# A change to a kernel

A Trainium2 kernel in raw Bass. Each change is traced through the code before it is run; then its result is given, and at the end why.

## The inputs

From the reference program:

~~~python
kernel_name = 'mk_perceiver_d4_seqx_r4_e7b688'
~~~

The reference program's inputs, by name, type and shape:

~~~text
x: float32 [32, 32, 256]
ctx_1024: float32 [32, 257, 256]
mask_BxS2_ff1: float32 [32, 257]
L0_xattn_wq: float32 [256, 256]
L0_xattn_wk: float32 [256, 256]
L0_xattn_wv: float32 [256, 256]
L0_xattn_ln_gamma: float32 [256]
L0_xattn_ln_beta: float32 [256]
L0_xattn_dense_w: float32 [256, 256]
L0_xattn_dense_b: float32 [256]
L0_attn_W_Q: float32 [256, 256]
L0_attn_W_K: float32 [256, 256]
L0_attn_W_V: float32 [256, 256]
L0_attn_W_O: float32 [256, 256]
L0_ffn_scale: float32 [256]
L0_ffn_centroids: float32 [8, 256]
L0_ffn_up_w: float32 [8, 256, 1024]
L0_ffn_down_w: float32 [8, 512, 256]
L1_xattn_ln_g: float32 [256]
L1_xattn_ln_b: float32 [256]
L1_xattn_cln_g: float32 [256]
L1_xattn_cln_b: float32 [256]
L1_xattn_Wq: float32 [256, 1024]
L1_xattn_Wkv: float32 [256, 128]
L1_xattn_Wo: float32 [1024, 256]
L1_xattn_Wff1: float32 [256, 2048]
L1_xattn_Wff2: float32 [1024, 256]
L1_attn_W_attn: float32 [1536, 256]
L1_attn_W_proj: float32 [256, 1024]
L1_ffn_gate_w: float32 [8, 256]
L1_ffn_gate_b: float32 [8]
L1_ffn_w1: float32 [8, 256, 1024]
L1_ffn_b1: float32 [8, 1024]
L1_ffn_w3: float32 [8, 256, 1024]
L1_ffn_b3: float32 [8, 1024]
L1_ffn_w2: float32 [8, 512, 256]
L1_ffn_b2: float32 [8, 256]
L1_ffn_sw1: float32 [256, 1024]
L1_ffn_sb1: float32 [1024]
L1_ffn_sw3: float32 [256, 1024]
L1_ffn_sb3: float32 [1024]
L1_ffn_sw2: float32 [512, 256]
L1_ffn_sb2: float32 [256]
L2_xattn_Wq: float32 [256, 256]
L2_xattn_bq: float32 [256]
L2_xattn_Wk: float32 [256, 256]
L2_xattn_bk: float32 [256]
L2_xattn_Wv: float32 [256, 256]
L2_xattn_bv: float32 [256]
L2_xattn_Wo: float32 [256, 256]
L2_xattn_bo: float32 [256]
L2_attn_w_q: float32 [256, 256]
L2_attn_w_k: float32 [256, 64]
L2_attn_w_v: float32 [256, 64]
L2_attn_w_o: float32 [256, 256]
L2_ffn_gate_w: float32 [8, 256]
L2_ffn_expert_w: float32 [8, 256, 256]
L3_xattn_Wq: float32 [256, 512]
L3_xattn_Wkv: float32 [256, 1024]
L3_xattn_Wout: float32 [512, 256]
L3_xattn_gm: float32 [256]
L3_xattn_bm: float32 [256]
L3_xattn_gl: float32 [256]
L3_xattn_bl: float32 [256]
L3_attn_Wq: float32 [256, 256]
L3_attn_Wk: float32 [256, 256]
L3_attn_Wv: float32 [256, 256]
L3_attn_gq: float32 [16]
L3_attn_gk: float32 [16]
L3_attn_Wo: float32 [256, 256]
L3_attn_bo: float32 [256]
L3_attn_ln_w: float32 [256]
L3_attn_ln_b: float32 [256]
L3_ffn_Wg: float32 [256, 6]
L3_ffn_bg: float32 [6]
L3_ffn_W1: float32 [6, 256, 512]
L3_ffn_b1: float32 [6, 512]
L3_ffn_W2: float32 [6, 512, 256]
L3_ffn_b2: float32 [6, 256]
~~~

## The kernel

This version passes the check below. Parts that the changes do not touch are left out, as marked.

~~~python
from contextlib import ExitStack
import concourse.bass as bass
import numpy as np
from concourse import mybir
F32 = mybir.dt.float32
ALU = mybir.AluOpType
ACT = mybir.ActivationFunctionType
AX = mybir.AxisListType
P = 128
B, S, D = 32, 32, 256
CTX = 257
NT = B * S // P
C = D // P
# ... lines 14 to 22 left out
        self.X = self.sb("X", [P, NT, D])
        self.H = self.sb("H", [P, NT, D])
        self.HT = self.sb("HT", [P, C, NT * P])
# ... lines 26 to 28 left out
        self.before = self.consts[:, 2 * P:2 * P + NT * NT].rearrange("p (a b) -> p a b", b=NT)
# ... lines 30 to 40 left out
        self.PS = es.enter_context(nc.psum_tensor("PS", [P, 8, 512], F32))
# ... lines 42 to 62 left out
class Arena:
    def __init__(self, core, layer):
        self.mem, self.at = core.weights[layer % 2], 2 * EXPERTS[layer][1] if layer in EXPERTS else 0
    def take(self, *shape):
# ... lines 67 to 74 left out
        elif len(shape) == 3:
# ... lines 76 to 105 left out
        self.core = core
# ... lines 107 to 129 left out
    def scalar(self, act, eps):
        c, nc = self.core, self.core.nc
        self.uses_act += 1
        act.wait_ge(self.moments_done, self.uses_act)
        nc.scalar.activation(c.std[:], c.moments[:, :, 1], ACT.Sqrt, bias=eps).then_inc(self.std_done, 1)
class Flip:
    def __init__(self, core):
        self.core = core
# ... lines 138 to 141 left out
    def tensor(self, pe, src, rows_done, before, order=None):
        c, nc = self.core, self.core.nc
        if self.uses["pe"]:
            self.ready(pe, "pe")
        self.uses["pe"] += 1
        for half in range(2):
            for ch in range(C):
                for t in range(4 * half, 4 * half + 4):
                    pe.wait_ge(rows_done, before + t + 1)
                    to, rows = c.PS[:, 2 * half + ch, (t % 4) * P:(t % 4 + 1) * P], src[:, t, ch * P:(ch + 1) * P]
                    if order is None:
                        last = nc.tensor.transpose(to, rows, c.ident[:])
                    else:
                        last = nc.tensor.matmul(to, rows, order, start=True, stop=True)
                last.then_inc(self.flipped, 1)
    def scalar(self, act, dst, scale=None, bias=None):
        c, nc, n = self.core, self.core.nc, self.uses["act"]
        self.uses["act"] += 1
        for half in range(2):
            act.wait_ge(self.flipped, 4 * n + 2 * half + 1)
            bank, to = c.PS[:, 2 * half, :], dst[:, 0, half * 512:(half + 1) * 512]
            if scale is None:
                last = nc.scalar.copy(to, bank)
            elif bias is None:
                last = nc.scalar.activation(to, bank, ACT.Copy, scale=scale[:, 0:1])
            else:
                last = nc.scalar.activation(to, bank, ACT.Identity, bias=bias[:, 0:1], scale=scale[:, 0:1])
            last.then_inc(self.copied_act, 1)
    def vector(self, dve, dst, scale=None, bias=None):
        c, nc, n = self.core, self.core.nc, self.uses["dve"]
        self.uses["dve"] += 1
        for half in range(2):
# ... lines 174 to 177 left out
            elif bias is None:
# ... lines 179 to 189 left out
class SelfAttention:
    def __init__(self, core, es, name, kind, scale):
        self.core, self.name, self.kind, self.scale = core, name, kind, scale
# ... lines 193 to 203 left out
        self.qk_copied, self.v_copied = sem("qk_copied"), sem("v_copied")
# ... lines 205 to 210 left out
    def project(self, pe, xT, xT_v, wqk, wv):
        nc, PS = self.core.nc, self.core.PS
        for t in range(NT):
# ... lines 214 to 218 left out
            if t >= 2:
                pe.wait_ge(self.v_copied, t - 1)
# ... lines 221 to 224 left out
        nc, PS = self.core.nc, self.core.PS
# ... lines 226 to 229 left out
    def copy_v(self, dve):
        nc, PS = self.core.nc, self.core.PS
        for t in range(NT):
            dve.wait_ge(self.v_done, t + 1)
            nc.vector.tensor_copy(self.V[:, t, :], PS[:, 6 + t % 2, 0:D]).then_inc(self.v_copied, 1)
# ... lines 235 to 248 left out
        nc, PS = self.core.nc, self.core.PS
# ... lines 250 to 272 left out
        nc, PS = self.core.nc, self.core.PS
# ... lines 274 to 293 left out
        nc, PS, step = self.core.nc, self.core.PS, self.core.dve_step
# ... lines 295 to 330 left out
        nc, PS = self.core.nc, self.core.PS
# ... lines 332 to 340 left out
        nc, PS, X = self.core.nc, self.core.PS, self.core.X
# ... lines 342 to 363 left out
        self.core, self.E, self.K, self.T = core, experts, choices, choices * NT + experts - 1
# ... lines 365 to 367 left out
        self.tile_counts, self.before = sb("tile_counts", [P, NT, E]), sb("before", [P, NT, E])
# ... lines 369 to 374 left out
        self.counted, self.done = core.sem(f"{name}_counted"), core.sem(f"{name}_placed")
    def tensor(self, pe, chosen, chosen_done):
        nc, PS, n = self.core.nc, self.core.PS, NT * self.E
        pe.wait_ge(chosen_done, 1)
        rows = chosen[:].rearrange("p t e -> p (t e)")
        nc.tensor.matmul(PS[:, 4, 0:n], self.core.lower, rows, start=True, stop=True)
        nc.tensor.matmul(PS[:, 4, n:2 * n], self.ones[:], rows, start=True, stop=True).then_inc(self.counted, 1)
        pe.wait_ge(self.done, 1)
    def vector(self, dve, choices):
        nc, PS, E, T = self.core.nc, self.core.PS, self.E, self.T
# ... lines 385 to 420 left out
class SortedExperts:
    def __init__(self, core, es, name, layer, kind, choices, shared=False):
        self.core, self.name, self.kind, self.layer = core, name, kind, layer
        self.E, self.K, self.S = EXPERTS[layer][0] - shared, choices, NT * shared
# ... lines 425 to 435 left out
        self.hidden, self.side = ring("hidden", [P, 4, P]), ring("side", [P, 4, P])
# ... lines 437 to 446 left out
        self.flipped, self.copied, self.up_done, self.side_done = sem("flipped"), sem("copied"), sem("up_done"), sem("side_done")
        self.hidden_done, self.down_done, self.out_copied = sem("hidden_done"), sem("down_done"), sem("out_copied")
# ... lines 449 to 492 left out
    def load(self, sp):
        S, of = self.S, lambda t: t.rearrange("(i p) d -> p i d", p=P)
# ... lines 495 to 500 left out
        def store(q, j):
            n = RING * q + j
            sp.wait_ge(self.out_copied, n + 1)
# ... lines 504 to 520 left out
    def scatter(self, pool, rows, rows_done, rows_before):
        nc, S, T, K, dram = self.core.nc, self.S, self.T, self.K, self.core.dram
# ... lines 523 to 526 left out
        def load(i):
            j, row = (S + i) % RING, at(ap=self.places.weight_row[:, i:i + 1], axis=0)
            for part, loaded, read, columns in ((up_dram, self.up_in, self.hidden_done, slice(0, self.up_width)),
# ... lines 530 to 546 left out
    def tensor(self, pe, xT, between=lambda: None):
        nc, PS, S, U = self.core.nc, self.core.PS, self.S, self.units
# ... lines 549 to 555 left out
        def up(q, j, shared):
# ... lines 557 to 561 left out
            for u in range(U):
                if U == 2:
                    at_least(pe, (self.gate_done, self.hidden_done)[u], n)
                    bank, mats = 2 * u, [w[key][:, :, 512 * u:512 * (u + 1)] for key in ("up1", "up3")]
                else:
                    at_least(pe, self.hidden_done, n - (RING - 1))
# ... lines 568 to 573 left out
                done.then_inc(self.up_done, 1)
        def down(q, j, shared):
            n = RING * q + j
            w = self.shared if shared else self.weights[j]
            pe.wait_ge(self.hidden_done, n + 1)
            at_least(pe, self.out_copied, n)
            if not shared:
                pe.wait_ge(self.down_in[j], 16 * self.nth(q, j))
            for m in range(4):
                done = nc.tensor.matmul(PS[:, 7, 0:D], self.hidden[j][:, m, :], w["down"][:, m, :], start=(m == 0), stop=(m == 3))
# ... lines 584 to 594 left out
    def scalar(self, act):
        nc, PS, S = self.core.nc, self.core.PS, self.S
        def copy_rows(q, j):
            n = RING * q + j
            act.wait_ge(self.flipped, n + (1 - S))
            at_least(act, self.up_done, self.units * (n - (RING - 1)))
            done = nc.scalar.copy(self.xT[j][:].rearrange("p c n -> p (c n)"), PS[:, 6, 0:C * P])
            done.then_inc(self.copied, 1)
        def turn(q, j, shared):
            n = RING * q + j
            w = self.shared if shared else self.weights[j]
            if self.sorted_next(n, shared):
                copy_rows(*after(q, j))
            if self.kind == "glu":
                act.wait_ge(self.up_done, n + 1)
                at_least(act, self.hidden_done, n - (RING - 1))
                nc.scalar.activation(self.side[j][:].rearrange("p m n -> p (m n)"), PS[:, 2 * j + 1, :], ACT.Silu).then_inc(self.side_done, 1)
            elif self.kind == "gelu":
                act.wait_ge(self.up_done, n + 1)
                at_least(act, self.down_done, n - (RING - 1))
                for m in range(4):
                    done = nc.scalar.activation(self.hidden[j][:, m, :], PS[:, 2 * j, m * P:(m + 1) * P], ACT.Gelu, bias=w["b1"][:, m:m + 1])
                done.then_inc(self.hidden_done, 1)
            else:
                for u in range(2):
                    act.wait_ge(self.up_done, 2 * n + (u + 1))
                    at_least(act, (self.gate_done, self.hidden_done)[u], n)
                    for m in range(4):
                        done = nc.scalar.activation(self.side[u][:, m, :], PS[:, 2 * u, m * P:(m + 1) * P], ACT.Identity, bias=w["b1"][:, 4 * u + m:4 * u + m + 1])
                    done.then_inc(self.side_done, 1)
                    if u == 0:
                        act.wait_ge(self.gate_done, n + 1)
                        at_least(act, self.hidden_done, n)
                        nc.scalar.activation(self.sigmoid[:], self.gated[:], ACT.Sigmoid, scale=1.702).then_inc(self.sigmoid_done, 1)
        self.over(act, lambda: S or copy_rows(0, 0), turn, lambda: None)
    def vector(self, dve, weights, between=lambda: None):
        nc, PS, X, S, step = self.core.nc, self.core.PS, self.core.X, self.S, self.core.dve_step
        def copy_out(q, j, shared):
            n = RING * q + j
            dve.wait_ge(self.down_done, n + 1)
            if shared:
                x = X[:, bass.ds(n, 1), :].rearrange("p t d -> p (t d)")
                nc.vector.tensor_tensor(x, PS[:, 7, 0:D], x, ALU.add).then_inc(self.out_copied, 1)
# ... lines 638 to 640 left out
            nc.vector.tensor_copy(self.out[j][:], PS[:, 7, 0:D]).then_inc(self.out_copied, 1)
        def hidden_units(q, j, shared):
            n = RING * q + j
            w = self.shared if shared else self.weights[j]
            if self.kind == "glu":
                dve.wait_ge(self.side_done, n + 1)
                at_least(dve, self.down_done, n - (RING - 1))
                nc.vector.tensor_tensor(self.hidden[j][:].rearrange("p m n -> p (m n)"), PS[:, 2 * j, :],
                                        self.side[j][:].rearrange("p m n -> p (m n)"), ALU.mult).then_inc(self.hidden_done, 1)
            elif self.kind == "swiglu":
                for u in range(2):
                    p = self.product[u]
                    dve.wait_ge(self.side_done, 2 * n + (u + 1))
                    for m in range(4):
                        done = nc.vector.scalar_tensor_tensor(p[:, m, :], PS[:, 2 * u + 1, m * P:(m + 1) * P], w["b3"][:, 4 * u + m:4 * u + m + 1],
                                                              self.side[u][:, m, :], ALU.add, ALU.mult)
# ... lines 657 to 665 left out
                nc.vector.tensor_tensor(self.hidden[j][:], p[:], self.sigmoid[:], ALU.mult).then_inc(self.hidden_done, 1)
# ... lines 667 to 693 left out
    nc, PS, n = core.nc, core.PS, wg.shape[2]
# ... lines 695 to 700 left out
        self.core, self.n = core, n
        self.gateT = core.sb(f"{name}_gateT", [n, NT * P], es)
        self.flipped, self.copied, self.done, self.added = (core.sem(f"{name}_bias_{x}") for x in ("flipped", "copied", "done", "added"))
    def tensor(self, pe, gate, gate_done, b2):
        nc, PS = self.core.nc, self.core.PS
        pe.wait_ge(gate_done, 1)
        for t in range(NT):
            last = nc.tensor.transpose(PS[0:self.n, 4 + t // 4, (t % 4) * P:(t % 4 + 1) * P], gate[:, t, :], self.core.ident[:])
        last.then_inc(self.flipped, 1)
        pe.wait_ge(self.copied, 1)
        for t in range(NT):
            last = nc.tensor.matmul(PS[:, 4 + t // 2, (t % 2) * D:(t % 2 + 1) * D], self.gateT[:, t * P:(t + 1) * P], b2[0:self.n, :],
                                    start=True, stop=True)
        last.then_inc(self.done, 1)
        pe.wait_ge(self.added, 1)
    def vector(self, dve):
        nc, PS, X = self.core.nc, self.core.PS, self.core.X
# ... lines 718 to 737 left out
class ContextNorm:
    SLOTS = 4
    def __init__(self, core):
        self.core = core
# ... lines 742 to 748 left out
        self.computed, self.loads = False, 0
# ... lines 750 to 799 left out
    def scalar(self, act):
        nc = self.core.nc
        act.wait_ge(self.spread_done, 1)
        nc.scalar.activation(self.std_last[:], self.moments_last[:, 1:2], ACT.Sqrt, bias=self.core.eps5[0:B, :])
        nc.scalar.activation(self.std[:], self.std[:], ACT.Sqrt, bias=self.core.eps5).then_inc(self.std_done, 1)
    def tensor(self, pe):
        nc = self.core.nc
        pe.wait_ge(self.ready, 1)
        for c in range(C):
            done = nc.tensor.transpose(self.core.PS[:, 7, c * B:(c + 1) * B], self.last[:, c * P:(c + 1) * P], self.core.ident[0:B, 0:B])
        done.then_inc(self.flipped, 1)
        pe.wait_ge(self.lastT_done, 1)
def l0_cross(core, load_next):
    nc, PS, norm, flip, dve_step, pool_step = core.nc, core.PS, core.norm, core.flip, core.dve_step, core.pool_step
# ... lines 814 to 825 left out
    with ExitStack() as es:
# ... lines 827 to 998 left out
        def _(dve):
# ... lines 1000 to 1054 left out
            dve.sem_inc(kv_kept, 2)
# ... lines 1056 to 1149 left out
    nc, PS, norm, flip, dve_step = core.nc, core.PS, core.norm, core.flip, core.dve_step
# ... lines 1151 to 1228 left out
def l1_cross(core, load_next):
    nc, PS, norm, flip, dve_step, cn = core.nc, core.PS, core.norm, core.flip, core.dve_step, core.ctx_norm
    HB = 8
    DH = 64
    w = core.arena(3)
    wq, wkv, wo = w.take(C, HB * P), w.take(C, 3 * DH), w.take(HB, D)
    ff1, ff2 = w.take(C, 2 * HB * P), w.take(HB, D)
    ln_g, ln_b, cln_g, cln_b = w.take(C), w.take(C), w.take(C), w.take(C)
    half_of = w.take(2)
    scale = DH ** -0.5
    U = 4
    with ExitStack() as es:
        sb = lambda n, shape: core.sb("l1x_" + n, shape, es)
        two = lambda n, shape: [sb(f"{n}{i}", shape) for i in range(2)]
        sem = lambda n: core.sem("l1x_" + n)
        QT = sb("QT", [P, HB, NT * P])
        hidden = AT = sb("AT", [P, HB, NT * P])
        side = [core.H[:, 2 * i:2 * i + 2, :].rearrange("p t d -> p (t d)") for i in range(2)]
        last_cols = sb("last_cols", [P, C, B])
        ctx, ctx_n, ctxT = two("ctx", [P, 2, D]), two("ctx_n", [P, 2, D]), two("ctxT", [P, C, CTX])
        queries, kT, V, V_last = two("queries", [P, 2, HB, S]), two("kT", [P, CTX]), two("V", [P, 2, DH]), two("V_last", [P, U, DH])
        last_rows = sb("last_rows", [B, DH])
        V_last_all = core.HT[0:U, :, :].rearrange("p c n -> p (c n)").rearrange("p (b d) -> p b d", d=DH)
        probs, probsT, probsT_last = two("probs", [P, U, CTX]), two("probsT", [P, 2, U * P]), two("probsT_last", [P, P])
        top, total = two("top", [P, U]), two("total", [P, U])
        cn.allocate(es, "l1x")
        rows_done, normed_done, q_done, q_copied = sem("rows_done"), sem("normed_done"), sem("q_done"), sem("q_copied")
        up_done, side_done, hidden_done, ff_done, ff_added = (sem(n) for n in ("up_done", "side_done", "hidden_done", "ff_done", "ff_added"))
        last_cols_done, ctx_normed, ctx_flipped, ctxT_copied = (sem(n) for n in ("last_cols_done", "ctx_normed", "ctx_flipped", "ctxT_copied"))
        last_v_done, last_rows_done, last_stored = sem("last_v_done"), sem("last_rows_done"), sem("last_stored")
        zeros_set, last_placed, V_last_done = sem("zeros_set"), sem("last_placed"), sem("V_last_done")
        last_v_dram = nc.dram_tensor("l1x_last_v_dram", (B, DH), F32).ap()
        queries_done, k_done, v_done, k_copied, v_copied = (sem(n) for n in ("queries_done", "k_done", "v_done", "k_copied", "v_copied"))
        sim_done, top_done, exps_done, probs_done = (sem(n) for n in ("sim_done", "top_done", "exps_done", "probs_done"))
        pt_done, pt_copied_act, pt_copied_dve = sem("pt_done"), sem("pt_copied_act"), sem("pt_copied_dve")
        pv_done, out_copied, out_done = sem("pv_done"), sem("out_copied"), sem("out_done")
        block = es.enter_context(nc.Block())
        @block.sync
        def _(sp):
            cn.load(sp, ctx + ctx_n)
            load_next(sp)
            sp.wait_ge(last_rows_done, 1)
            sp.dma_start(last_v_dram, last_rows[:]).then_inc(last_stored, 16)
            sp.wait_ge(last_stored, 16)
            for u in range(U):
                sp.dma_start(V_last_all[u:u + 1, :, :], last_v_dram.unsqueeze(0)).then_inc(last_placed, 16)
            with sp.Fori(0, B // 2 - 1) as i:
                for j in range(2):
                    sp.wait_ge(ctx_normed, 2 * i + (j + 1))
                    sp.dma_start(ctx[j][:], core.dram["ctx"][2 * i + (j + 2), 0:2 * P, :].rearrange("(h p) d -> p h d", p=P)).then_inc(cn.slot_in[j], 16)
        @block.gpsimd
        def _(pool):
            for j in range(2):
                nc.gpsimd.memset(V_last[j][:], 0.0).then_inc(zeros_set, 1)
                nc.gpsimd.memset(probsT_last[j][:], 0.0).then_inc(zeros_set, 1)
            pool.wait_ge(zeros_set, 4)
            pool.wait_ge(q_copied, 2 * HB)
            pool.wait_ge(last_cols_done, 1)
            pool.wait_ge(last_placed, 16 * U)
            pool.wait_ge(core.consts_in, 16)
            def prepare(b, j):
                at_least(pool, sim_done, 2 * b - 2)
                nc.gpsimd.tensor_copy(ctxT[j][:, :, 2 * P:CTX], last_cols[:, :, bass.ds(b, 1)])
                nc.gpsimd.tensor_tensor(queries[j][:], bcast(QT[:, :, bass.ds(b * S, S)], 1, 2), bcast(bcast(half_of, 2, HB), 3, S), ALU.mult).then_inc(queries_done, 1)
                at_least(pool, pv_done, b - 1)
                nc.gpsimd.tensor_tensor(V_last[j][0:U], V_last_all[:, bass.ds(b, 1), :].to_broadcast([U, U, DH]), bcast(core.ident[0:U, 0:U], 2, DH), ALU.mult).then_inc(V_last_done, 1)
            prepare(0, 0)
            prepare(1, 1)
            with pool.Fori(0, B // 2 - 1) as i:
                for j in range(2):
                    prepare(2 * i + (j + 2), j)
        @block.tensor
        def _(pe):
            pe.wait_ge(core.consts_in, 16)
            pe.wait_ge(core.weights_in[3], 16)
            flip.tensor(pe, core.H, normed_done, 0)
            flip.ready(pe, "pe")
            for n in range(2 * HB):
                o, half = n // 2, n % 2
                if n >= 4:
                    pe.wait_ge(q_copied, n - 3)
                for c in range(C):
# ... lines 1311 to 1318 stand in the diff
                    for c in range(C):
# ... lines 1320 to 1340 stand in the diff
                    for half in range(2):
                        done = nc.tensor.transpose(PS[:, 5, (2 * c + half) * P:(2 * c + half + 1) * P], ctx_n[j][:, half, c * P:(c + 1) * P], core.ident[:])
                done.then_inc(ctx_flipped, 1)
            def keys_values(b, j):
                pe.wait_ge(ctxT_copied, b + 1)
                pe.wait_ge(queries_done, b + 1)
                for half in range(2):
                    for c in range(C):
                        done = nc.tensor.matmul(PS[:, 6, half * DH:(half + 1) * DH], ctxT[j][:, c, half * P:(half + 1) * P], wkv[:, c, P:P + DH], start=(c == 0), stop=(c == 1))
                done.then_inc(v_done, 1)
                for c in range(C):
                    done = nc.tensor.matmul(PS[:, 4, 0:CTX], wkv[:, c, 0:P], ctxT[j][:, c, :], start=(c == 0), stop=(c == 1))
                done.then_inc(k_done, 1)
            def sim(b, j):
                pe.wait_ge(queries_done, b + 1)
                for u in range(U):
                    done = nc.tensor.matmul(PS[:, u, 0:CTX], queries[j][:, u // 2, 4 * (u % 2):4 * (u % 2) + 4, :].rearrange("p h q -> p (h q)"),
                                            kT[j][:], start=True, stop=True)
                    if u % 2:
                        done.then_inc(sim_done, 1)
            def flip_probs(b, j):
                pe.wait_ge(probs_done, b + 1)
                for half in (1, 0):
                    if not half and exists(b + 1):
                        pe.wait_ge(k_copied, b + 2)
                        pe.wait_ge(v_copied, b + 2)
                    elif half and exists(b + 2):
                        pe.wait_ge(ctxT_copied, b + 3)
                    for u in range(U):
                        nc.tensor.transpose(PS[:, 4 + half, u * P:(u + 1) * P], probs[j][:, u, half * P:(half + 1) * P], core.ident[:])
                nc.tensor.transpose(PS[0:U, 6, 3 * P:4 * P], probs[j][:, :, 2 * P], core.ident[:]).then_inc(pt_done, 1)
            def weigh(b, j):
                pe.wait_ge(pt_copied_act, b + 1)
                pe.wait_ge(pt_copied_dve, b + 1)
                pe.wait_ge(V_last_done, b + 1)
                pe.wait_ge(out_copied, b + 1)
                for n in range(2):
                    for key in range(3):
                        for par in range(2):
                            u = 2 * par + n
                            value, weight = ((V[j][:, key, :], probsT[j][:, key, u * P:(u + 1) * P]) if key < 2 else
                                             (V_last[j][:, u, :], probsT_last[j][:]))
# ... lines 1383 to 1398 stand in the diff
                sim(b + 1, 1 - j)
                weigh(b, j)
                if exists(b + 3):
                    flip_context(b + 3, 1 - j)
                if exists(b + 2):
                    keys_values(b + 2, j)
            def last(b, j):
                flip_probs(b, j)
                weigh(b, j)
            over_batches(pe, first, turn, last)
            pe.wait_ge(out_copied, B + 1)
            for t in range(NT):
                for m in range(HB):
                    done = nc.tensor.matmul(PS[:, 4 + t // 2, (t % 2) * D:(t % 2 + 1) * D], AT[:, m, t * P:(t + 1) * P],
                                            wo[:, m, :], start=(m == 0), stop=(m == HB - 1))
                if t % 2:
                    done.then_inc(out_done, 1)
        @block.scalar
        def _(act):
            norm.begin(act)
            act.wait_ge(core.weights_in[3], 16)
            norm.scalar(act, core.eps5)
            norm.scalar(act, core.eps5)
            flip.scalar(act, core.HT, ln_g, ln_b)
            for n in range(2 * HB):
# ... lines 1424 to 1436 stand in the diff
                for c in range(C):
                    done = nc.scalar.activation(ctxT[j][:, c, 0:2 * P], PS[:, 5, c * 2 * P:(c + 1) * 2 * P], ACT.Identity, bias=cln_b[:, c:c + 1], scale=cln_g[:, c:c + 1])
                done.then_inc(ctxT_copied, 1)
            def copy_keys(b, j):
                act.wait_ge(k_done, b + 1)
                nc.scalar.copy(kT[j][:], PS[:, 4, 0:CTX]).then_inc(k_copied, 1)
            def exps(b, j):
                for u in range(U):
                    if u % 2 == 0:
                        act.wait_ge(top_done, 2 * b + (u // 2 + 1))
                    done = nc.scalar.activation(probs[j][:, u, :], PS[:, u, 0:CTX], ACT.Exp, bias=top[j][:, u:u + 1], scale=scale,
                                                accum_out=total[j][:, u:u + 1])
                    if u % 2:
                        done.then_inc(exps_done, 1)
            def copy_probs(b, j):
                act.wait_ge(pt_done, b + 1)
                nc.scalar.copy(probsT[j][:, 0, :], PS[:, 4, :]).then_inc(pt_copied_act, 1)
            def copy_out(b, j):
# ... lines 1455 to 1467 stand in the diff
                exps(b + 1, 1 - j)
                copy_out(b, j)
                if exists(b + 3):
                    copy_context(b + 3, 1 - j)
                if exists(b + 2):
                    copy_keys(b + 2, j)
            def last(b, j):
                copy_probs(b, j)
                copy_out(b, j)
            over_batches(act, first, turn, last)
        @block.vector
        def _(dve):
            dve.wait_ge(core.x_in, 16)
            norm.vector(dve, core.X, core.H, rows_done)
            dve.wait_ge(rows_done, NT)
            norm.vector(dve, core.H, core.H, normed_done)
            dve.wait_ge(core.weights_in[3], 16)
# ... lines 1485 to 1497 stand in the diff
                done = nc.vector.tensor_scalar(last_cols[:, c, :], cn.lastT[:, c, :], cln_g[:, c:c + 1], cln_b[:, c:c + 1], ALU.mult, ALU.add)
            done.then_inc(last_cols_done, 1)
            dve.wait_ge(last_cols_done, 1)
            before = 16 * (cn.loads + (0 if cn.computed else B // cn.SLOTS))
            dve.wait_ge(zeros_set, 4)
            dve.wait_ge(last_v_done, 1)
            nc.vector.tensor_copy(last_rows[:], PS[0:B, 6, 0:DH]).then_inc(last_rows_done, 1)
            def norm_context(b, j):
                at_least(dve, ctx_flipped, b - 1)
                dve.wait_ge(cn.slot_in[j], 8 * b + (before + 16 - 8 * j))
                for h in range(2):
                    done = nc.vector.tensor_scalar(ctx_n[j][:, h, :], ctx[j][:, h, :], cn.rstd[:, b, h:h + 1], cn.shift[:, b, h:h + 1], ALU.mult, ALU.add)
                done.then_inc(ctx_normed, 1)
            def copy_values(b, j):
                dve.wait_ge(v_done, b + 1)
                at_least(dve, pv_done, b - 1)
                nc.vector.tensor_copy(V[j][:].rearrange("p h d -> p (h d)"), PS[:, 6, 0:2 * DH]).then_inc(v_copied, 1)
            def tops(b, j):
                for n in range(2):
                    dve.wait_ge(sim_done, 2 * b + (n + 1))
                    t = top[j][:, 2 * n:2 * n + 2]
                    dve_step(dve, nc.vector.reduce_max(t, PS[:, 2 * n:2 * n + 2, 0:CTX], AX.X))
                    nc.vector.tensor_scalar(t, t, -scale, None, ALU.mult).then_inc(top_done, 1)
            def weights(b, j):
                for n in range(2):
                    dve.wait_ge(exps_done, 2 * b + (n + 1))
                    t = total[j][:, 2 * n:2 * n + 2]
                    dve_step(dve, nc.vector.reciprocal(t, t))
                    for u in range(2 * n, 2 * n + 2):
                        done = nc.vector.tensor_scalar(probs[j][:, u, :], probs[j][:, u, :], total[j][:, u:u + 1], None, ALU.mult)
                done.then_inc(probs_done, 1)
            def copy_probs(b, j):
                dve.wait_ge(pt_done, b + 1)
                nc.vector.tensor_copy(probsT[j][:, 1, :], PS[:, 5, :])
                nc.vector.tensor_copy(probsT_last[j][0:U], PS[0:U, 6, 3 * P:4 * P]).then_inc(pt_copied_dve, 1)
# ... lines 1533 to 1541 stand in the diff
                copy_probs(b, j)
                if exists(b + 3):
                    norm_context(b + 3, 1 - j)
                tops(b + 1, 1 - j)
                weights(b + 1, 1 - j)
                if exists(b + 2):
                    copy_values(b + 2, j)
            def last(b, j):
                copy_probs(b, j)
            over_batches(dve, first, turn, last, lambda i: dve_step.enter(i, 8), dve_step.leave)
            for n in range(NT // 2):
                dve.wait_ge(out_done, n + 1)
                x = core.X[:, 2 * n:2 * n + 2, :]
                nc.vector.tensor_tensor(x, PS[:, 4 + n, :].rearrange("p (t d) -> p t d", t=2), x, ALU.add)
        cn.loads, cn.computed = cn.loads + B // 2 + (0 if cn.computed else B // cn.SLOTS), True
def l1_self(core, load_next):
    nc, PS, norm, flip, dve_step, pool_step = core.nc, core.PS, core.norm, core.flip, core.dve_step, core.pool_step
    SETS, HEADS, DH = 4, 16, D // 16
    QB = SETS * C
    UNITS = NT * SETS
    LAG = SETS + 3
    PROJECT = LAG + SETS + 1
    assert SETS == TB
    w = core.arena(4)
    wq, wk, wv, wo = w.take(C, SETS * D), w.take(C, D), w.take(C, D), w.take(SETS * C, D)
    causal, head_of, batch_of = w.take(S), w.take(8), w.take(TB)
    scale = DH ** -0.5
    with ExitStack() as es:
        sb = lambda n, shape: core.sb("l1a_" + n, shape, es)
        two = lambda n, shape: [sb(f"{n}{i}", shape) for i in range(2)]
        sem = lambda n: core.sem("l1a_" + n)
        QT, KT = sb("QT", [P, QB, NT * P]), sb("KT", [P, C, NT * P])
        V = core.H[:].rearrange("p t (h two d) -> p t h two d", two=2, d=DH)
        padded = two("padded", [P, TB, HEADS // 2, 2, 2, DH])
        spread = two("spread", [P, C, TB, 8, S])
        scores, probsT = two("scores", [P, HEADS, S]), two("probsT", [P, HEADS, SETS, S])
        probs = [sb(f"probs{i}", [P, HEADS, S]) for i in range(3)]
        top, total = two("top", [P, HEADS]), two("total", [P, HEADS])
        rowsT = two("rowsT", [P, C, SETS, TB, S])
        rows_done, padded_done, qk_done, v_done = sem("rows_done"), sem("padded_done"), sem("qk_done"), sem("v_done")
        qk_act, qk_dve, v_copied = sem("qk_act"), sem("qk_dve"), sem("v_copied")
# ... lines 1583 to 1590 left out
        def _(pool):
# ... lines 1592 to 1604 left out
            def pad_values(u):
                if u == 0:
                    pool.wait_ge(v_copied, NT // 2)
                if u >= 2:
                    pool.wait_ge(out_done, TB * (u - 1))
                for side in range(2):
                    done = nc.gpsimd.tensor_tensor(padded[u % 2][:, :, :, side, side, :], bcast(V[:, u, :, side, :], 1, TB),
                                                   bcast(bcast(batch_of, 2, HEADS // 2), 3, DH), ALU.mult)
# ... lines 1613 to 1625 left out
        def _(pe):
# ... lines 1627 to 1645 left out
            def values(u, b):
# ... lines 1647 to 1651 left out
                for c in range(C):
                    for side in range(2):
                        for block_at in range(4):
                            h = 8 * c + 2 * block_at + side
                            done = nc.tensor.matmul(PS[block_at * 32:(block_at + 1) * 32, 4 + b, c * P:(c + 1) * P],
                                                    padded[u % 2][:, b, h // 2, side].rearrange("p two d -> p (two d)"),
                                                    probsT[u % 2][:, h].rearrange("p g q -> p (g q)"),
                                                    start=(side == 0), stop=(side == 1))
# ... lines 1660 to 1672 left out
            pe.wait_ge(v_copied, NT // 2)
# ... lines 1674 to 1722 left out
        def _(dve):
# ... lines 1724 to 1726 left out
            for j in range(NT // 2):
                dve.wait_ge(v_done, j + 1)
                done = nc.vector.tensor_copy(V[:, 2 * j:2 * j + 2].rearrange("p t h two d -> p (t h two d)"), PS[:, j, :])
                done.then_inc(v_copied, 1)
# ... lines 1731 to 1769 left out
def l1_feed_forward(core, load_next):
    nc, PS, norm, flip, dve_step = core.nc, core.PS, core.norm, core.flip, core.dve_step
# ... lines 1772 to 1774 left out
    with ExitStack() as es:
# ... lines 1776 to 1793 left out
        def _(pe):
# ... lines 1795 to 1801 left out
            pe.wait_ge(ex.out_copied, ex.N)
# ... lines 1803 to 1840 left out
def l2_cross(core, load_next):
    nc, PS, norm, flip, dve_step = core.nc, core.PS, core.norm, core.flip, core.dve_step
# ... lines 1843 to 1847 left out
    last_tokens = w.take(C, B)
    scale = 16.0 ** -0.5
    U = 4
    with ExitStack() as es:
# ... lines 1852 to 1854 left out
        QT, AT = sb("QT", [P, C, NT * P]), sb("AT", [P, C, NT * P])
# ... lines 1856 to 1860 left out
        rows_done, q_done, q_copied = sem("rows_done"), sem("q_done"), sem("q_copied")
        ctx_in = [sem("ctx_in0"), sem("ctx_in1")]
        spread_done, k_done, v_done, k_copied, v_copied = (sem(n) for n in ("spread_done", "k_done", "v_done", "k_copied", "v_copied"))
        sim_done, top_done, exps_done, probs_done = sem("sim_done"), sem("top_done"), sem("exps_done"), sem("probs_done")
        last_v_done, last_rows_done, last_placed, V_last_done = sem("last_v_done"), sem("last_rows_done"), sem("last_placed"), sem("V_last_done")
# ... lines 1866 to 1871 left out
        def _(sp):
# ... lines 1873 to 1875 left out
            sp.wait_ge(last_rows_done, 1)
# ... lines 1877 to 1886 left out
        def _(pool):
# ... lines 1888 to 1893 left out
            pool.wait_ge(q_copied, 4)
# ... lines 1895 to 1908 left out
        def _(pe):
# ... lines 1910 to 1919 left out
            for c in range(C):
                last = nc.tensor.matmul(PS[0:B, 7, 0:D], last_tokens[:, c, :], wv[:, c, :], start=(c == 0), stop=(c == 1))
            last.then_inc(last_v_done, 1)
            def keys_values(b, j):
                pe.wait_ge(ctx_in[j], 8 * b + (16 - 8 * j))
                for half in range(2):
                    for c in range(C):
                        last = nc.tensor.matmul(PS[:, 5, half * D:(half + 1) * D], ctxT[j][:, c, half * P:(half + 1) * P], wv[:, c, :], start=(c == 0), stop=(c == 1))
                last.then_inc(v_done, 1)
                for o in range(C):
                    for c in range(C):
                        last = nc.tensor.matmul(PS[:, 4 + 2 * o, 0:CTX], wk[:, c, o * P:(o + 1) * P], ctxT[j][:, c, :], start=(c == 0), stop=(c == 1))
                    last.then_inc(k_done, 1)
# ... lines 1933 to 1940 left out
            def flip_probs(b, j):
                pe.wait_ge(probs_done, b + 1)
                for half in (1, 0):
                    if exists(b + 1):
                        pe.wait_ge((k_copied, v_copied)[half], b + 2)
# ... lines 1946 to 1961 left out
            def first():
                pe.wait_ge(q_copied, 4)
                for b in range(2):
                    if b:
                        pe.wait_ge(v_copied, b)
                        pe.wait_ge(k_copied, b)
                    keys_values(b, b)
                pe.wait_ge(k_copied, 1)
                sim(0, 0)
            def turn(b, j):
# ... lines 1972 to 1974 left out
                if exists(b + 2):
                    keys_values(b + 2, j)
# ... lines 1977 to 1988 left out
        def _(act):
# ... lines 1990 to 1993 left out
            for n in range(4):
                o, half = n // 2, n % 2
                act.wait_ge(q_done, n + 1)
                nc.scalar.activation(QT[:, o, half * 512:(half + 1) * 512], PS[:, n, :], ACT.Identity, bias=bq[:, o:o + 1]).then_inc(q_copied, 1)
            def copy_keys(b, j):
# ... lines 1999 to 2001 left out
                done.then_inc(k_copied, 1)
# ... lines 2003 to 2024 left out
        def _(dve):
# ... lines 2026 to 2030 left out
            dve.wait_ge(last_v_done, 1)
            nc.vector.tensor_tensor(last_rows[:], PS[0:B, 7, 0:D], bv[0:B, :], ALU.add).then_inc(last_rows_done, 1)
            dve.sem_inc(own_done, 1)
            def copy_values(b, j):
                dve.wait_ge(v_done, b + 1)
                at_least(dve, pv_done, b - 1)
                nc.vector.tensor_tensor(V[j][:], PS[:, 5, :].rearrange("p (k d) -> p k d", k=2), bcast(bv, 1, 2), ALU.add).then_inc(v_copied, 1)
# ... lines 2038 to 2062 left out
            def first():
                copy_values(0, 0)
                copy_values(1, 1)
                tops(0, 0)
                weights(0, 0)
            def turn(b, j):
# ... lines 2069 to 2072 left out
                if exists(b + 2):
                    copy_values(b + 2, j)
# ... lines 2075 to 2155 left out
def l2_feed_forward(core, load_next):
    nc, PS, norm, flip, dve_step = core.nc, core.PS, core.norm, core.flip, core.dve_step
# ... lines 2158 to 2160 left out
    with ExitStack() as es:
# ... lines 2162 to 2190 left out
        def _(dve):
            dve.sem_inc(summed, 4)
# ... lines 2193 to 2215 left out
def l3_cross(core, load_next):
    nc, PS, norm, flip, cn = core.nc, core.PS, core.norm, core.flip, core.ctx_norm
    dve_step, pool_step = core.dve_step, core.pool_step
    HEADS, DH = 8, 64
# ... lines 2220 to 2225 left out
    scale = DH ** 0.5
    with ExitStack() as es:
# ... lines 2228 to 2232 left out
        last_cols, last_rows = sb("last_cols", [P, C, B]), sb("last_rows", [B, D])
# ... lines 2234 to 2240 left out
        if not cn.computed:
            cn.allocate(es, "l3x")
        rows_done, normed_done, affine_done, stored = sem("rows_done"), sem("normed_done"), sem("affine_done"), sem("stored")
        q_done, q_copied, qw_done, qw_act, qw_dve = sem("q_done"), sem("q_copied"), sem("qw_done"), sem("qw_act"), sem("qw_dve")
        rest_in = [sem("rest_in0"), sem("rest_in1")]
        last_done, hat_done, ctx_flipped, ctxT_copied = sem("last_done"), sem("hat_done"), sem("ctx_flipped"), sem("ctxT_copied")
# ... lines 2247 to 2250 left out
        before = 16 * (cn.loads + (0 if cn.computed else B // cn.SLOTS))
        block = es.enter_context(nc.Block())
        @block.sync
        def _(sp):
            if cn.computed:
                for j in range(2):
                    sp.dma_start(ctx[j][:], tile(j)).then_inc(cn.slot_in[j], 16)
            else:
                cn.load(sp, ctx + hat)
# ... lines 2260 to 2270 left out
            def load_context(b, j):
                sp.wait_ge(hat_done, b - 1)
                sp.dma_start(ctx[j][:], tile(b)).then_inc(cn.slot_in[j], 16)
# ... lines 2274 to 2287 left out
        def _(pool):
# ... lines 2289 to 2292 left out
            def prepare(b, j):
# ... lines 2294 to 2296 left out
                nc.gpsimd.tensor_copy(keysT[j][:, :, KEYS - 1:KEYS], last_cols[:, :, bass.ds(b, 1)]).then_inc(prep_done, 1)
# ... lines 2298 to 2314 left out
        def _(pe):
# ... lines 2316 to 2319 left out
            for n in range(2 * M):
                m, half = n // 2, n % 2
                if n >= 4:
                    pe.wait_ge(q_copied, n - 3)
# ... lines 2324 to 2327 left out
            pe.wait_ge(q_copied, 2 * M)
            for n in range(M * C * 2):
# ... lines 2330 to 2333 left out
                for par in range(2):
                    rows = slice(DH * par, DH * (par + 1))
                    nc.tensor.matmul(PS[:, 4 + 2 * (n % 2) + par, :], wkT[rows, m, c * P:(c + 1) * P], QT[rows, m, half * 512:(half + 1) * 512],
                                     start=True, stop=True).then_inc(qw_done, 1)
            if not cn.computed:
                pe.wait_ge(qw_dve, HEADS * C)
                cn.tensor(pe)
            def flip_context(b, j):
                pe.wait_ge(hat_done, b + 1)
                at_least(pe, ctxT_copied, b)
                for c in range(C):
                    for half in range(2):
                        done = nc.tensor.transpose(PS[:, 6, (2 * c + half) * P:(2 * c + half + 1) * P], hat[j][:, half, c * P:(c + 1) * P], core.ident[:])
                done.then_inc(ctx_flipped, 1)
            def sim(b, j):
                pe.wait_ge(ctxT_copied, b + 1)
# ... lines 2350 to 2374 left out
            def first():
                pe.wait_ge(qw_act, HEADS * C)
                pe.wait_ge(qw_dve, HEADS * C)
                flip_context(0, 0)
                flip_context(1, 1)
                sim(0, 0)
            def turn(b, j):
# ... lines 2382 to 2384 left out
                if exists(b + 2):
                    flip_context(b + 2, j)
# ... lines 2387 to 2391 left out
            for n in range(2 * M):
# ... lines 2393 to 2395 left out
                for par in range(2):
                    for c in range(C):
                        at = (2 * m + par) * DH
                        done = nc.tensor.matmul(PS[DH * par:DH * (par + 1), n % 2, :], wv[:, c, at:at + DH], QW[:, c, 2 * m + par, half * 512:(half + 1) * 512],
# ... lines 2400 to 2410 left out
        def _(act):
# ... lines 2412 to 2415 left out
            if not cn.computed:
                cn.scalar(act)
            flip.scalar(act, core.HT, gl, bl)
            for n in range(2 * M):
                act.wait_ge(q_done, n + 1)
                nc.scalar.copy(QT[:, n // 2, (n % 2) * 512:(n % 2 + 1) * 512], PS[:, 4 + n % 4, :]).then_inc(q_copied, 1)
# ... lines 2422 to 2426 left out
            def normalise(b, j):
                act.wait_ge(cn.slot_in[j], 8 * b + (before + 16 - 8 * j))
                at_least(act, ctx_flipped, b - 1)
                at_least(act, tokens_done, b - 1)
                for h in range(2):
                    done = nc.scalar.activation(hat[j][:, h, :], ctx[j][:, h, :], ACT.Identity, bias=cn.shift[:, b, h:h + 1], scale=cn.rstd[:, b, h:h + 1])
                done.then_inc(hat_done, 1)
            def copy_context(b, j):
# ... lines 2435 to 2439 left out
                done.then_inc(ctxT_copied, 1)
# ... lines 2441 to 2468 left out
        def _(dve):
# ... lines 2470 to 2474 left out
            if not cn.computed:
                cn.vector_stats(dve, ctx + hat)
# ... lines 2477 to 2485 left out
            if not cn.computed:
                cn.vector_finish(dve)
            for c in range(C):
                nc.vector.tensor_scalar(last_cols[:, c, :], cn.lastT[:, c, :], gm[:, c:c + 1], bm[:, c:c + 1], ALU.mult, ALU.add)
            nc.vector.tensor_tensor(last_rows[:], cn.last[:], gm_row[0:B, :], ALU.mult).then_inc(last_done, 1)
# ... lines 2491 to 2493 left out
            dve.sem_inc(px_copied, 1)
# ... lines 2495 to 2529 left out
        cn.loads, cn.computed = cn.loads + B // 2 + (0 if cn.computed else B // cn.SLOTS), True
# ... lines 2531 to 2620 left out
    nc, PS, norm, flip, dve_step = core.nc, core.PS, core.norm, core.flip, core.dve_step
# ... lines 2622 to 2707 left out
        core = Core(nc, es, dram)
# ... lines 2709 to 2734 left out
def layout(a):
# ... lines 2736 to 2759 left out
    wkv = a["L1_xattn_Wkv"]
    out["ctx"] = ctx
    out["pack3"] = packed([
        by_chunk(a["L1_xattn_Wq"]), by_chunk(np.concatenate([wkv[:, 0:64], wkv[:, 0:64], wkv[:, 64:128]], axis=1)), by_chunk(a["L1_xattn_Wo"]),
# ... lines 2764 to 2815 left out
~~~

## The check

Each version is built for the chip and then run in the instruction-level simulator with its race detector on. The run must end, and the outputs must be finite and agree with the reference within bounds. A version can fail by a data race, a semaphore race, a deadlock, NaN or inf, wrong values, a read of memory that it has not written, or a refusal by the build. The simulator fills memory that was never written with NaN and refuses most reads of bytes that still belong to an earlier tile. The race detector takes semaphore waits and drains, with what follows from them, as order. Queue order serves between TensorE's matmuls and transposes, except in the row-tile case below; on another engine it does not order a compute instruction's write after an earlier compute instruction's read, whatever the distance. It also counts as data races, when nothing orders them, two engines on one PSUM bank and 32-partition quadrant, reads included; two matmuls from different row tiles of one tiling mode into one bank and quadrant; and two Pool instructions in which different Q7 cores both read or both write the same 16 partitions, the cores being counted from each operand's start partition. A wait on an engine's compute instruction covers its earlier compute instructions. Most reads of SBUF or PSUM bytes last written under another tensor's name are refused, padding included.

## Change 1, to the kernel above

~~~diff
--- before.py
+++ after.py
@@ -1311,8 +1311,18 @@
                     done = nc.tensor.matmul(PS[:, 4 + n % 4, :], wq[:, c, o * P:(o + 1) * P], core.HT[:, c, half * 512:(half + 1) * 512],
                                             start=(c == 0), stop=(c == 1))
                 done.then_inc(q_done, 1)
+            def last_tokens():
+                pe.wait_ge(q_copied, 2 * HB)
+                if not cn.computed:
+                    cn.tensor(pe)
+                pe.wait_ge(last_cols_done, 1)
+                for c in range(C):
+                    done = nc.tensor.matmul(PS[0:B, 6, 0:DH], last_cols[:, c, :], wkv[:, c, P:P + DH], start=(c == 0), stop=(c == 1))
+                done.then_inc(last_v_done, 1)
             for n in range(2 * HB):
                 m, half = n // 2, n % 2
+                if n == 2:
+                    last_tokens()
                 if n >= 2:
                     pe.wait_ge(hidden_done, n - 1)
                 for g in range(2):
@@ -1320,21 +1330,6 @@
                         done = nc.tensor.matmul(PS[:, 2 * (n % 2) + g, :], ff1[:, c, (g * HB + m) * P:(g * HB + m + 1) * P],
                                                 core.HT[:, c, half * 512:(half + 1) * 512], start=(c == 0), stop=(c == 1))
                 done.then_inc(up_done, 1)
-            pe.wait_ge(hidden_done, 2 * HB)
-            pe.wait_ge(q_copied, 2 * HB)
-            for t in range(NT):
-                if t >= 3:
-                    pe.wait_ge(ff_added, t - 2)
-                for m in range(HB):
-                    done = nc.tensor.matmul(PS[:, 4 + t % 3, 0:D], hidden[:, m, t * P:(t + 1) * P], ff2[:, m, :], start=(m == 0), stop=(m == HB - 1))
-                done.then_inc(ff_done, 1)
-            if not cn.computed:
-                cn.tensor(pe)
-            pe.wait_ge(ff_added, NT)
-            pe.wait_ge(last_cols_done, 1)
-            for c in range(C):
-                done = nc.tensor.matmul(PS[0:B, 6, 0:DH], last_cols[:, c, :], wkv[:, c, P:P + DH], start=(c == 0), stop=(c == 1))
-            done.then_inc(last_v_done, 1)
             def flip_context(b, j):
                 pe.wait_ge(ctx_normed, b + 1)
                 for c in range(C):
@@ -1383,16 +1378,28 @@
                             done = nc.tensor.matmul(PS[DH * par:DH * (par + 1), 7, n * P:(n + 1) * P], value, weight, start=(key == 0), stop=(key == 2))
                 done.then_inc(pv_done, 1)
             def first():
+                pe.wait_ge(hidden_done, 2 * HB)
                 flip_context(0, 0)
-                pe.wait_ge(ctxT_copied, 1)
-                flip_context(1, 1)
-                pe.wait_ge(last_rows_done, 1)
-                keys_values(0, 0)
-                pe.wait_ge(ctxT_copied, 2)
-                flip_context(2, 0)
-                pe.wait_ge(v_copied, 1)
-                pe.wait_ge(k_copied, 1)
-                keys_values(1, 1)
+                for t in range(NT):
+                    if t >= 3:
+                        pe.wait_ge(ff_added, t - 2)
+                    for m in range(HB):
+                        done = nc.tensor.matmul(PS[:, t % 3, 0:D], hidden[:, m, t * P:(t + 1) * P], ff2[:, m, :], start=(m == 0), stop=(m == HB - 1))
+                    done.then_inc(ff_done, 1)
+                    if t == 0:
+                        pe.wait_ge(ctxT_copied, 1)
+                        flip_context(1, 1)
+                    elif t == 2:
+                        pe.wait_ge(last_rows_done, 1)
+                        keys_values(0, 0)
+                    elif t == 3:
+                        pe.wait_ge(ctxT_copied, 2)
+                        flip_context(2, 0)
+                    elif t == 5:
+                        pe.wait_ge(v_copied, 1)
+                        pe.wait_ge(k_copied, 1)
+                        keys_values(1, 1)
+                pe.wait_ge(ff_added, NT)
                 sim(0, 0)
             def turn(b, j):
                 flip_probs(b, j)
@@ -1424,13 +1431,13 @@
                 o, half = n // 2, n % 2
                 act.wait_ge(q_done, n + 1)
                 nc.scalar.copy(QT[:, o, half * 512:(half + 1) * 512], PS[:, 4 + n % 4, :]).then_inc(q_copied, 1)
+            if not cn.computed:
+                cn.scalar(act)
             for n in range(2 * HB):
                 act.wait_ge(up_done, n + 1)
                 if n >= 2:
                     act.wait_ge(hidden_done, n - 1)
                 nc.scalar.activation(side[n % 2], PS[:, 2 * (n % 2) + 1, :], ACT.Silu).then_inc(side_done, 1)
-            if not cn.computed:
-                cn.scalar(act)
             def copy_context(b, j):
                 act.wait_ge(ctx_flipped, b + 1)
                 at_least(act, k_done, b - 1)
@@ -1455,13 +1462,13 @@
                 act.wait_ge(pv_done, b + 1)
                 nc.scalar.copy(AT[:, :, bass.ds(b * S, S)], PS[:, 7, 0:2 * P].rearrange("p (m q) -> p m q", m=HB)).then_inc(out_copied, 1)
             def first():
-                act.wait_ge(ff_done, NT)
-                act.sem_inc(out_copied, 1)
                 copy_context(0, 0)
                 copy_context(1, 1)
                 copy_keys(0, 0)
                 copy_context(2, 0)
                 copy_keys(1, 1)
+                act.wait_ge(ff_done, NT)
+                act.sem_inc(out_copied, 1)
                 exps(0, 0)
             def turn(b, j):
                 copy_probs(b, j)
@@ -1485,13 +1492,6 @@
             flip.vector(dve, core.HT, ln_g, ln_b)
             if not cn.computed:
                 cn.vector_stats(dve, ctx + ctx_n)
-            for n in range(2 * HB):
-                m, half = n // 2, n % 2
-                dve.wait_ge(side_done, n + 1)
-                nc.vector.tensor_tensor(hidden[:, m, half * 512:(half + 1) * 512], PS[:, 2 * (n % 2), :], side[n % 2], ALU.mult).then_inc(hidden_done, 1)
-            for t in range(NT):
-                dve.wait_ge(ff_done, t + 1)
-                nc.vector.tensor_tensor(core.X[:, t, :], PS[:, 4 + t % 3, 0:D], core.X[:, t, :], ALU.add).then_inc(ff_added, 1)
             if not cn.computed:
                 cn.vector_finish(dve)
             for c in range(C):
@@ -1533,9 +1533,19 @@
             def first():
                 norm_context(0, 0)
                 norm_context(1, 1)
-                norm_context(2, 0)
-                copy_values(0, 0)
-                copy_values(1, 1)
+                for n in range(2 * HB):
+                    m, half = n // 2, n % 2
+                    dve.wait_ge(side_done, n + 1)
+                    nc.vector.tensor_tensor(hidden[:, m, half * 512:(half + 1) * 512], PS[:, 2 * (n % 2), :], side[n % 2], ALU.mult).then_inc(hidden_done, 1)
+                for t in range(NT):
+                    dve.wait_ge(ff_done, t + 1)
+                    nc.vector.tensor_tensor(core.X[:, t, :], PS[:, t % 3, 0:D], core.X[:, t, :], ALU.add).then_inc(ff_added, 1)
+                    if t == 0:
+                        norm_context(2, 0)
+                    elif t == 3:
+                        copy_values(0, 0)
+                    elif t == 6:
+                        copy_values(1, 1)
                 tops(0, 0)
                 weights(0, 0)
             def turn(b, j):
~~~

### Trace

1. Hunks in the diff's order:
 - PE, up loop: adds `last_tokens()`, called at `n == 2`. It touches bank 7 (`cn.tensor`), bank 6, `last_cols_done` and `last_v_done`.
 - PE: removes the old block with waits `hidden_done` 16, `q_copied` 16 and `ff_added` NT, the ff2 matmuls in banks 4 to 6, `cn.tensor` and the last-token matmul.
 - PE `first`: starts with `hidden_done` 16. The ff2 matmuls now use banks 0 to 2 and interleave with context flips and keys/values, and `ff_added` NT stands before `sim(0, 0)`.
 - ACT: `cn.scalar` moves ahead of the Silu loop.
 - ACT `first`: `ff_done` NT and the `out_copied` seed move after the copies.
 - DVE: the hidden and ff2-add loops leave the place before `cn.vector_finish`.
 - DVE `first`: these loops reappear after `norm_context(0)` and `norm_context(1)`, with `norm_context(2)`, `copy_values(0)` and `copy_values(1)` inside.

2. Can `last_tokens` hang? PE issues up n=0 and n=1 into banks 0 to 3, then waits `q_copied` 16. ACT's q copies do not depend on FF. `cn.tensor` waits `ready`; ACT's `cn.scalar` now runs before any Silu, so it does not wait for `hidden_done`. After the bank 7 transposes PE waits `lastT_done` and then `last_cols_done`, which DVE raises without needing FF. DVE waits `zeros_set` 4 from the pool's first four memsets, then `last_v_done`, which PE raises. The bodies of `vector_stats` and `vector_finish` are left out, but none of the printed waits close a cycle here.

3. Are banks 6 and 7 free at that point? Their last q contents are consumed once `q_copied` is 16. The up matmuls use banks 0 to 3 only. `last_rows` is copied from bank 6 before `last_rows_done`, and PE waits for that before `keys_values(0, 0)` writes bank 6. Those banks are in order.

4. What does the earlier `last_rows_done` release? DVE raises it after `last_v_done`, so PE has issued only up n=0 and n=1 by then. SP runs:
 `sp.wait_ge(last_rows_done, 1)`, then the store of `last_rows` to `last_v_dram`, then `sp.wait_ge(last_stored, 16)`, then
 `sp.dma_start(V_last_all[u:u + 1, :, :], last_v_dram.unsqueeze(0))` for u=0 to 3.
 Where does `V_last_all` live? `V_last_all = core.HT[0:U, :, :]...`: it is partitions 0 to 3 of HT. HT holds C x NT*P = 2 x 1024 = 2048 floats per partition, and the view is B x DH = 32 x 64 = 2048. The four DMAs overwrite all of HT on those four partitions.

5. Who still reads HT? Every up matmul has the moving operand `core.HT[:, c, half * 512:(half + 1) * 512]` over all 128 partitions.
 - n=0, 1: issued before `last_tokens`, so their completion precedes `last_v_done` and hence the DMA. The Trainium skill's TensorE page says matmuls complete in program order.
 - n=2: waits `hidden_done` 1. DVE raises that in `first`, after it has issued `last_rows_done` and two `norm_context` calls. The read therefore comes after the event that released SP.
 - n=8: waits `hidden_done` 7, again after SP's release; it reads half 0 of both chunks.
 - n=15: waits `hidden_done` 14 and reads half 1.
 So 14 of the 16 up steps read HT with no wait on `last_placed`, and SP's DMAs wait for nothing that those steps raise.

6. Does something indirect order them? PE's `hidden_done` waits reach back to DVE and ACT, neither of which waits on `last_placed` there. SP before the DMAs waits only on `last_rows_done` and `last_stored`, plus whatever `cn.load` and `load_next` do ahead of them. Could an unseen wait in those two cover up n=15? Up n=2 needs `hidden_done` 1, which needs DVE past `norm_context(0)`; that waits `slot_in[0]` at 128+16=144 if not computed. A `load_next` waiting for `hidden_done` 16 of this layer is not in its printed arguments: it is called as `load_next(sp)` and receives no layer semaphore. The only later consumer of `last_placed` is the pool's `pool.wait_ge(last_placed, 16 * U)`, which gates `prepare`, not the up matmuls.
 In the old order, `last_v_done` followed the wait `hidden_done` 16 and all of ff2, so HT was dead by the time SP wrote it. The removed block carried that order away. SP's DMA write against PE's reads of HT[0:4] is unordered.

7. Would the values differ too? If a DMA lands during n=2 to 15, the contraction takes last-token value rows in place of the normalised X on four of the 128 rows per chunk. The numbers stay finite. The unordered pair exists on every schedule, so the race comes ahead of any value comparison.

8. Remaining order in `first`. PE waits `hidden_done` 16, so banks 0 to 3 are consumed: each hidden product follows its Silu by `side_done`. ff2 at t=3 reuses bank 0 after `ff_added` 1, and t=7 reuses bank 1 after `ff_added` 5. `sim(0, 0)` writes banks 0 to 3 after `ff_added` 8. Banks 4, 5 and 6 belong to keys, context and values, disjoint from 0 to 2, so no bank conflict arises there.

9. Is there a deadlock in the interleaving? At t=0 PE waits `ctxT_copied` 1; ACT reaches `copy_context(0)` right after the Silus. DVE adds t=0, then `norm_context(2, 0)` needs `ctx_flipped` 1 (given) and `slot_in[0]` 160; SP's loop supplies that after `ctx_normed` 1. At t=2, `keys_values(0, 0)` needs `queries_done` 1, which comes from the pool after `last_placed`. At t=3 `flip_context(2, 0)` needs `ctx_normed` 3, raised after t=0's add. At t=5 `v_copied` 1 needs DVE past add t=3, whose `ff_done` 4 is already issued. `copy_values(1, 1)` after t=6 needs `v_done` 2, issued at t=5. It drains.

10. AT aliases `hidden`. Its first write in `copy_out` needs `pv_done` 1, and `weigh` waits `out_copied` 1, seeded only after `ff_done` 8, so the ff2 reads are done. That suspicion closes.

11. Weighing: step 6's overlap of SP's `V_last_all` DMA with PE's HT reads holds on every schedule. Wrong values are possible but secondary, and no hang appears in the printed lines. The forecast is a data race on HT.

Verdict before the run: it fails with a data race (chance of passing: 3 in 100).

### Result

The version failed with a data race.

~~~text
RaceCondition: Single-core race (core 0)
WRITE(HT) without proper synchronization with prior op READ(HT) which is PE instruction #1711, but this WRITE is only synchronized with PE instructions through #1708. The current op is SDMA packets on HWDGE queue of SP (qSPDynamicHW) engines 0 (#115 on engine 0).
Prior Instruction I-3347 :  PE Matmult out=[dt.float32@PS_set+512:[[4096, 128], [1, 512]]] in=[dt.float32@HT_set:[[2048, 128], [1, 512]], dt.float32@weights1_set+5632:[[10640, 128], [1, 128]]] start_tensor_calc=True stop_tensor_calc=False tile_size=(128, 128) tile_position=(0, 0) 
Current Instruction I-3131 :  SP DMACopy wait:S[l1x_last_stored]>=16 out=[dt.float32@HT_set:[[2048, 1], [1, 2048]]] in=[dt.float32@l1x_last_v_dram_set:[[2048, 1], [1, 2048]]] queue=qSPDynamicHW mode=Copy oob_is_err=True cce_op=AluOpType.bypass single_packet=False ant_dge_precooked=True  update:S[l1x_last_placed]+=16
~~~

## Trying a fix

Step 6 found this. PE #1711 is up n=2, g=1, c=0 (bank 1, half 0); #1708 is the matmul raising `last_v_done`. DMA I-3131 (SP), the first of the four, fills `V_last_all[0:1]`, HT's partition 0, knowing only that. SP must wait `up_done` 16, the direct signal for all HT reads.

~~~diff
--- before.py
+++ after.py
@@ -1271,4 +1271,5 @@
             sp.dma_start(last_v_dram, last_rows[:]).then_inc(last_stored, 16)
             sp.wait_ge(last_stored, 16)
+            sp.wait_ge(up_done, 2 * HB)
             for u in range(U):
                 sp.dma_start(V_last_all[u:u + 1, :, :], last_v_dram.unsqueeze(0)).then_inc(last_placed, 16)
~~~

All 16 up steps raise `up_done`, so every HT read completes before the four DMAs. The up loop needs contexts 0 and 1, already loaded by `cn.load`, and nothing that SP issues later; context 2 is needed only after ff2 at t=0. `queries_done` 1 is needed at t=2, after the wait can clear, so no cycle appears. The remaining risk is a second fault in the reordered phases or in left-out lines. Chance of passing: 88 in 100.

The patched version passed the check.

The run confirms that the added order ends the race and that nothing else fails the check; the patched version was not run on a chip. The patch cures the fault. It gives up the overlap of the four `V_last_all` DMAs with up steps 2 to 15, while the store of `last_rows` stays early. A separate buffer for `V_last_all` would keep that overlap, if space allows. That `cn.load` already loads contexts 0 and 1 is a guess at left-out lines, though a likely one.

## Why change 1 failed

The deciding rule is that unordered access to shared memory is a real hazard, DMA writes included; it comes from the check's own wording and from the Trainium skill's architecture page ("Trainium Architecture — The Big Picture"). Before the change, `last_v_done` came after `pe.wait_ge(hidden_done, 2 * HB)`, so `last_rows_done` also meant that HT was dead. A chip could feed value rows into the feed-forward; not run.

The trace in hindsight. The forecast was right, and for the right cause. Steps 4 to 6 decided it: the alias of HT, the 14 later up steps, and the removed `hidden_done` 16 wait.

The result settles step 6's open doubt: neither `cn.load` nor `load_next`, whose bodies are left out or not printed, orders the DMA behind the reads. The pass of the patched version supports the ordering of banks in steps 3 and 8, the absence of a hang in steps 2 and 9, and the order of the `hidden` reads before the `AT` writes in step 10, under the simulator only. Step 2 rested partly on the left-out bodies of `vector_stats` and `vector_finish`. Step 7's wrong values were not seen in a run.

To carry over. When a producer is moved earlier, follow its semaphore to each engine it releases, and check whether any write released by it, by an engine or a DMA, lands in memory that other work may still read or write; here the DMAs write `V_last_all`, a view of HT that later loop steps still read.
